# A change to a kernel

A Trainium2 kernel in raw Bass. Each change is traced through the code before it is run; then its result is given, and at the end why.

## The inputs

From the reference program:

~~~python
kernel_name = 'mk_adaln_d2_jaxref_r4_1e0c80'
~~~

The reference program's inputs, by name, type and shape:

~~~text
L0_attn_x: float32 [2, 2048, 256]
L0_attn_Wqkv: float32 [256, 768]
L0_attn_Wproj: float32 [256, 256]
L0_attn_lambda_q1: float32 [128]
L0_attn_lambda_k1: float32 [128]
L0_attn_lambda_q2: float32 [128]
L0_attn_lambda_k2: float32 [128]
L0_ffn_W: float32 [256, 256]
L0_ffn_b: float32 [256]
L0_ffn_V_r: float32 [256, 32]
L0_ffn_C: float32 [256, 32]
L0_c: float32 [2, 256]
L0_wmod: float32 [256, 1536]
L1_attn_w_qkv: float32 [384, 256]
L1_attn_w_out: float32 [256, 128]
L1_attn_b_out: float32 [256]
L1_ffn_attn_mask: bool [1024, 1024]
L1_ffn_Wg: float32 [256, 16]
L1_ffn_Wq: float32 [16, 256, 64]
L1_ffn_bq: float32 [16, 64]
L1_ffn_Wkv: float32 [16, 256, 128]
L1_ffn_bkv: float32 [16, 128]
L1_ffn_Wo: float32 [16, 64, 256]
L1_ffn_bo: float32 [256]
L1_ffn_ln_g: float32 [256]
L1_ffn_ln_b: float32 [256]
L1_c: float32 [2, 256]
L1_wmod: float32 [256, 1536]
~~~

## The kernel

This version passes the check below. Parts that the changes do not touch are left out, as marked.

~~~python
import math
from contextlib import ExitStack
import numpy as np
import concourse.bass as bass
from concourse import mybir
ALU = mybir.AluOpType
ACT = mybir.ActivationFunctionType
AX = mybir.AxisListType
F32 = mybir.dt.float32
BF16 = mybir.dt.bfloat16
P = 128
B, S, D = 2, 2048, 256
HD = 16
KV = 8
QH = 4
GROUPS = B * KV
ROWS = S // KV
C = 512
NJ = S // C
TB = C // P
HALF = P // 2
PARTS_Q = ((0, 0, 1, 1), (0, 2))
PARTS_K = ((0, 1, 0, 1), (2, 0))
SMALL = HD * len(PARTS_Q[1])
SMALL_ALL = SMALL + 2
# ... lines 26 to 29 left out
INNER = 128
# ... lines 31 to 33 left out
STEPS = len(B_STEPS)
# ... lines 35 to 37 left out
A_UNITS = [(j, t, c, hp) for j in range(NJ) for t in range(TB) for c in range(j + 1) for hp in range(QH // 2)]
UNITS = len(A_UNITS)
SIDES = (1, 0)
# ... lines 41 to 47 left out
    return min(at for _, at, _ in B_STEPS[s][1])
def masked(u):
    j, _, c, hp = A_UNITS[u]
    return c == j and hp == 0
def width_a(u):
    j, t, c, _ = A_UNITS[u]
# ... lines 54 to 56 left out
PREP_AT = {4: ("N", 0), **{6 + w: ("W", w) for w in range(WPARTS)}}
# ... lines 58 to 73 left out
    ends, done, other, k = [], 0, 0, 0
# ... lines 75 to 88 left out
LAST_STEP = STEPS * GROUPS
# ... lines 90 to 102 left out
        what, k = PREP_AT[s]
        out.append((what, {"N": 1, "W": WPARTS}[what] * (g + 2) + k))
    return out
TAIL = LAST_STEP + LAG + 1
USES = [use for n in range(TAIL) for use in uses_at(n)]
SLOTS = [slot for n in range(TAIL) for slot in [("B", n, h) for h in range(QH) if n < LAST_STEP] + uses_at(n)]
# ... lines 109 to 122 left out
def upto(count):
    return count.i * count.turns + count.n if isinstance(count, Turns) else count
LEAD_TURN = {A_LAST[j] + 4: j for j in NEXT}
HEAD_DMAS = QH + 1
BLOCKS = 2 * D // HD
# ... lines 128 to 130 left out
ROW_MODS = [(0, 0, (2, 5), 0), (0, 1, (2, 5), 0), (1, 0, (2, 3), 2), (1, 0, (4, 5), 4), (1, 1, (2, 3), 2), (1, 1, (4, 5), 4)]
def layer0_attention(nc, sems, keep, x, Wqkv, lq1, lk1, lq2, lk2, c0, wmod0, c1, wmod1):
    ident, mask_a, colmod, rowmod, attn = keep
    with ExitStack() as ctx:
        def sb(name, shape, dt=F32):
            return ctx.enter_context(nc.sbuf_tensor(name, shape, dt))
        def ps(name, shape, dt=F32):
            return ctx.enter_context(nc.psum_tensor(name, shape, dt))
        def sem(name):
            return sems.enter_context(nc.semaphore(name))
# ... lines 141 to 155 left out
        mv = sb("mv", [P, 2, 2])
# ... lines 157 to 188 left out
        scratch = [nc.dram_tensor(f"scratch{i}", [ROWS * 3 * D], F32, kind="Internal").ap() for i in range(2)]
# ... lines 190 to 194 left out
        ln_step, m_step, m_negated, o_inverted = sem("ln_step"), sem("m_step"), sem("m_negated"), sem("o_inverted")
# ... lines 196 to 220 left out
        block = ctx.enter_context(nc.Block())
# ... lines 222 to 438 left out
            def centre(n):
                dve.wait_ge(rstd_ready, upto(n + 1))
                if not (isinstance(n, int) and n == 0):
                    dve.wait_ge(hT_ready, upto(2 * n))
                dve.tensor_scalar(xhat[:, 0, :], xg[:, 0, :], mv[:, 0, 0:1], rstd[:, 0:1], ALU.subtract, ALU.mult)
                dve.tensor_scalar(xhat[:, 1, :], xg[:, 1, :], mv[:, 1, 0:1], rstd[:, 1:2], ALU.subtract, ALU.mult) \
                    .then_inc(xhat_ready, 1)
# ... lines 446 to 513 left out
            def invert(n):
                dve.wait_ge(o_taken, n + 1)
                if n:
                    dve.wait_ge(o_scaled, n)
                dve.reciprocal(o_rl[:, :, :], o_rows[:, :].rearrange("p (t h e) -> p t h e", t=TB, h=QH)[:, :, :, HD]) \
                    .then_inc(o_inverted, 1)
# ... lines 520 to 598 left out
            def exponential(n, h):
                at = first_col(n % STEPS)
                act.wait_ge(b_scored, QH * n + h + 1)
                if h == 0:
                    act.wait_ge(pv_done, START + max(n - P_RING + 1, 0))
                act.activation(probs[:, n % P_RING, h, at:C], b_bank[bank_no(("B", n, h))][:, at:C], ACT.Exp, scale=HD ** -0.5) \
                    .then_inc(b_exped, 1)
# ... lines 606 to 635 left out
        def _(pe):
# ... lines 637 to 678 left out
            def wait_for_bank(slot):
                if SLOT_NO[slot] >= B_RING:
                    was = SLOTS[SLOT_NO[slot] - B_RING]
                    if was[0] == "B":
                        pe.wait_ge(b_exped, START + QH * was[1] + was[2] + 1)
                    else:
                        emptied(*was)
# ... lines 686 to 733 left out
            def score(n, h, n2):
                par, (j, pieces) = n // STEPS % 2, B_STEPS[n % STEPS]
                slot, top = ("B", n, h), (HALF, SMALL_ALL)[n2]
                rows = slice(HALF * (h % 2), HALF * (h % 2) + top)
# ... lines 738 to 790 left out
            for n in range(TAIL):
                g, s = n // STEPS, n % STEPS
                ahead = list(units(n)) if n < LAST_STEP else []
                if n < LAST_STEP and s in J_FIRST:
                    pe.wait_ge(m_rows_in, 16 * QH * (NJ * g + J_FIRST.index(s) + 1))
                if any(u % UNITS == 0 for u in ahead):
                    pe.wait_ge(packs_in, 16 * PACK_DMAS * (ahead[-1] // UNITS + 1))
                if n < LAST_STEP:
                    two_heads(n, 0, ahead[0] if ahead else None)
                if LAG <= n < LAST_STEP + LAG:
                    meet_v(n - LAG)
                if n < LAST_STEP:
                    two_heads(n, 1, ahead[1] if len(ahead) > 1 else None)
                for use in uses_at(n):
                    wait_for_bank(use)
                    (what, k), bank = use, b_bank[bank_no(use)]
                    if what == "N":
                        turn_rows(k, bank)
                    if what == "W":
                        project(k // WPARTS, k % WPARTS, bank)
                    if what == "M":
                        turn_maxima(k, bank)
                    if what == "O":
# ... lines 814 to 820 stand in the diff
            return ctx.enter_context(nc.sbuf_tensor(name, shape, dt))
        def sem(name):
            return sems.enter_context(nc.semaphore(name))
        wp = sb("wp", [P, 2, D])
        wp_g = sb("wp_g", [P, B, 2, D])
        f_in = sb("f_in", [P, 2, D])
        fv_in = sb("fv_in", [P, 2, 32])
        fc_in = sb("fc_in", [P, 2, 32])
        fvT = sb("fvT", [32, 2, P])
        fcT = sb("fcT", [32, 2, P])
        w_eff = sb("w_eff", [P, B, 2, D])
        wq_in = sb("wq_in", [P, 3, D])
# ... lines 833 to 842 left out
        st = sb("st", [P, 2, B, 2, 6])
        mv = sb("mv2", [P, 2, B, 2, 2])
        ve = sb("ve", [P, 2, B, 2])
        rs = sb("rs", [P, 2, B, 2])
        half = sb("half", [P, 2])
        eps = sb("eps", [P, 2])
        bank = [[ctx.enter_context(nc.psum_tensor(f"bank{b}{n}", [P, C], F32)) for n in range(4)] for b in range(B)]
# ... lines 850 to 854 left out
        f_turned, f_taken, f_made, x2_made, h_turned, h_taken = (sem("f_turned"), sem("f_taken"), sem("f_made"), sem("x2_made"),
                                                                sem("h_turned"), sem("h_taken"))
        ln_step = [[sem(f"ln_step{n}{b}") for b in range(B)] for n in range(2)]
        ve_made = [[sem(f"ve_made{n}{b}") for b in range(B)] for n in range(2)]
        rs_made = [[sem(f"rs_made{n}{b}") for b in range(B)] for n in range(2)]
        xh_made = [[sem(f"xh_made{n}{b}") for b in range(B)] for n in range(2)]
        NB = S // ROWS
        GATED = 14
        def run(eng, turn):
            turn(0, True, False, False)
            turn(1, True, True, False)
            turn(2, True, True, True)
            with eng.Fori(3, NB - 1) as n:
                turn(Turns(n), True, True, True)
            turn(NB - 1, True, True, True)
            turn(NB, False, True, True)
            turn(NB + 1, False, False, True)
        def wait_over(eng, s, count):
            if not (isinstance(count, int) and count <= 0):
                eng.wait_ge(s, upto(count))
        block = ctx.enter_context(nc.Block())
        @block.sync
        def _(sp):
            sp.dma_start(wp[:, :, :], Wproj.rearrange("(k p) n -> p k n", p=P)).then_inc(w_loaded, 16)
            sp.dma_start(f_in[:, :, :], fW.rearrange("(k p) n -> p k n", p=P)).then_inc(w_loaded, 16)
            sp.dma_start(fv_in[:, :, :], fV.rearrange("(k p) n -> p k n", p=P)).then_inc(w_loaded, 16)
            sp.dma_start(fc_in[:, :, :], fC.rearrange("(k p) n -> p k n", p=P)).then_inc(w_loaded, 16)
            sp.dma_start(wq_in[:, :, :], w_qkv.rearrange("(k p) n -> p k n", p=P)).then_inc(w_loaded, 16)
            sp.dma_start(wo_in[:, :, :], w_out.rearrange("(k p) n -> p k n", p=P)).then_inc(w_loaded, 16)
            for k, v in enumerate((fb, b_out, ln_g, ln_b)):
                sp.dma_start(rows_in[:, k, :], v.rearrange("(o n) -> o n", o=1).broadcast_to([P, D])).then_inc(w_loaded, 16)
            for b in range(B):
# ... lines 887 to 892 stand in the diff
            pool.memset(eps[:, :], EPS).then_inc(half_set, 1)
            pool.wait_ge(half_set, 2)
            def deviation(n, which, b):
                pool.wait_ge(ln_step[which][b], upto(8 * n + 8))
                pool.tensor_tensor(ve[:, which, b, :], mv[:, which, b, :, 1], eps[:, :], ALU.add).then_inc(ve_made[which][b], 1)
                pool.wait_ge(ve_made[which][b], upto(n + 1))
                pool.tensor_tensor(rs[:, which, b, :], ve[:, which, b, :], half[:, :], ALU.pow).then_inc(rs_made[which][b], 1)
            def turn(n, a, bb, c):
                if a:
                    for b in range(B):
                        deviation(n, 0, b)
                if bb:
                    for b in range(B):
                        deviation(n - 1, 1, b)
                if a:
                    pool.wait_ge(gated, GATED)
                    for b in range(B):
                        pool.wait_ge(x1_made, upto(2 * n + b + 1))
                        wait_over(pool, x2_made, 2 * n + b - 1)
                        pool.tensor_tensor(x1b[:, b, :, :], x1[:, b, :, :], f_bias[:, b, :].unsqueeze(1).broadcast_to([P, 2, D]),
                                           ALU.add).then_inc(x1b_made, 1)
            run(pool, turn)
        @block.vector
        def _(dve):
# ... lines 917 to 939 left out
            def moments(n, which, b, src, made):
                dve.wait_ge(made, upto(2 * n + b + 1))
                for k in range(2):
                    dve.bn_stats(st[:, which, b, k, :], src(k)).then_inc(ln_step[which][b], 2)
                dve.wait_ge(ln_step[which][b], upto(8 * n + 4))
                for k in range(2):
                    dve.bn_aggr(mv[:, which, b, k, :], st[:, which, b, k, :]).then_inc(ln_step[which][b], 2)
            def centre(n, which, b, src, used):
                dve.wait_ge(rs_made[which][b], upto(n + 1))
                wait_over(dve, used, 2 * n + b - 1)
                for k in range(2):
                    ins = dve.tensor_scalar(xh[:, which, b, k, :], src(k), mv[:, which, b, k, 0:1], rs[:, which, b, k:k + 1],
                                            ALU.subtract, ALU.mult)
                ins.then_inc(xh_made[which][b], 1)
            def turn(n, a, bb, c):
                slot = lambda m, b: x2[:, bass.ds(upto(m), 1), b, :, :].rearrange("p m k d -> p (m k) d")
# ... lines 956 to 977 left out
            def stage(n):
                for b in range(B):
                    for t in range(2):
                        ins = act.activation(o_in[:, b, t, :].rearrange("p (g e) -> p g e", g=KV).unsqueeze(2),
                                             attn[:, KV * b:KV * (b + 1), bass.ds(upto(2 * n + t), 1), :], ACT.Copy)
                    ins.then_inc(o_copied, 1)
# ... lines 984 to 1014 left out
        def _(pe):
# ... lines 1016 to 1029 left out
            for k in range(2):
                for o in range(2):
                    cols = bank[1][k][:, P * o:P * (o + 1)]
# ... lines 1033 to 1037 left out
            def turn(n, a, bb, c):
# ... lines 1039 to 1073 left out
                if c:
                    m = n - 2
                    for b in range(B):
                        pe.wait_ge(xh_made[1][b], upto(m + 1))
                        wait_over(pe, h_taken, 2 * m + b - 1)
                        for k in range(2):
                            for cc in range(2):
                                ins = pe.transpose(bank[b][2][:, P * (2 * k + cc):P * (2 * k + cc + 1)],
                                                   xh[:, 1, b, cc, P * k:P * (k + 1)], ident[:, :])
                        ins.then_inc(h_turned, 1)
                if bb:
                    m = n - 1
                    for b in range(B):
                        pe.wait_ge(f_taken, upto(2 * m + b + 1))
                        wait_over(pe, x2_made, 2 * m + b - 1)
                        for cc in range(2):
                            for k in range(2):
                                ins = pe.matmul(bank[b][1][:, D * cc:D * (cc + 1)], fT[:, b, k, cc, :], w_eff[:, b, k, :],
# ... lines 1092 to 1115 stand in the diff
        banks = ([score_banks[:, C * n:C * (n + 1)] for n in range(5)] + [t[:, :] for t in turn_bank]
# ... lines 1117 to 1134 stand in the diff
            first = 0 if u % 2 == 0 else 5 - chunks[u]
            return score_banks[:, C * first:C * (first + chunks[u])]
        def width(u, g):
            return min(C, P * (TASKS[u][1] + 1) - C * g)
# ... lines 1139 to 1167 stand in the diff
                                    qkT[:, b, 1, C * g:C * g + w], start=True, stop=True)
                ins.then_inc(scored, 1)
            def wait_for_bank(turn):
# ... lines 1171 to 1215 stand in the diff
                w, scores = P * (TASKS[u][1] + 1), region(u)
# ... lines 1217 to 1462 stand in the diff
        def sb(name, shape):
            return ctx.enter_context(nc.sbuf_tensor(name, shape, F32))
        ident = sb("ident", [P, P])
        mask_a = sb("mask_a", [P, C])
        colmod = sb("colmod", [P, 6, 2, B])
        rowmod = sb("rowmod", [P, 6, B, D])
        attn = sb("attn", [P, GROUPS, S // P, 2 * HD])
        layer0_attention(nc, sems, (ident, mask_a, colmod, rowmod, attn), x, Wqkv, lq1, lk1, lq2, lk2, c0, wmod0, c1, wmod1)
        x2 = sb("x2", [P, KV, B, 2, D])
        h1T = sb("h1T", [P, B, 2, S])
# ... lines 1473 to 1485 stand in the diff
def kernel(**inputs):
    import concourse.bacc as bacc
    from concourse.bass_utils import run_bass_kernel_spmd
    nc = bacc.Bacc("TRN2", target_bir_lowering=False, num_devices=1)
    arrays, args = {}, []
    for name in _INS:
        a = np.ascontiguousarray(inputs[name])
        arrays[f"in_{name}"] = a
        args.append(nc.dram_tensor(f"in_{name}", a.shape, mybir.dt.from_np(a.dtype), kind="ExternalInput").ap())
    out = nc.dram_tensor("out_0", (B, S, D), F32, kind="ExternalOutput").ap()
    adaln_kernel(nc, *args, out)
    r = run_bass_kernel_spmd(nc, [arrays], core_ids=[0])
    return r.results[0]["out_0"]
~~~

## The check

Each version is built for the chip and then run in the instruction-level simulator with its race detector on. The run must end, and the outputs must be finite and agree with the reference within bounds. A version can fail by a data race, a semaphore race, a deadlock, NaN or inf, wrong values, a read of memory that it has not written, or a refusal by the build. The simulator fills memory that was never written with NaN and refuses most reads of bytes that still belong to an earlier tile.

## Change 1, to the kernel above

~~~diff
--- before.py
+++ after.py
@@ -814,7 +814,7 @@
                         turn_output(k, bank)
                 for u in ahead[2:]:
                     score_maxima(u)
-def layer0_out(nc, sems, keep, x, Wproj, fW, fb, fV, fC, w_qkv, w_out, b_out, ln_g, ln_b):
+def layer0_out(nc, sems, keep, x2_rows, x2_out, x, Wproj, fW, fb, fV, fC, w_qkv, w_out, b_out, ln_g, ln_b):
     ident, colmod, rowmod, attn, x2, h1T, w1T, woT, last_rows = keep
     with ExitStack() as ctx:
         def sb(name, shape, dt=F32):
@@ -887,6 +887,10 @@
                 for k in range(2):
                     sp.dma_start(x2[:, :, b, k, :], x[b, P * NB * k:P * NB * (k + 1), :].rearrange("(c n) d -> c n d", n=NB)) \
                         .then_inc(x_in, 16)
+            for n in range(NB):
+                for b in range(B):
+                    sp.wait_ge(x2_made, 2 * n + b + 1)
+                    sp.dma_start(x2_rows[b].rearrange("(k c n) d -> c k n d", c=P, n=NB)[:, :, n, :], x2[:, n, b, :, :]).then_inc(x2_out, 16)
         @block.gpsimd
         def _(pool):
             pool.memset(half[:, :], -0.5).then_inc(half_set, 1)
@@ -1092,24 +1096,41 @@
                                                 start=k == 0, stop=k == 1)
                         ins.then_inc(f_made, 1)
             run(pe, turn)
-def layer1_attention(nc, sems, keep, aoT, v1):
-    ident, h1T, w1T, tri = keep
+def layer1(nc, sems, keep, x2_rows, x2_out, out):
+    ident, h1T, w1T, tri, rowmod, woT, last_rows, pT_long, pT_short, v1 = keep
     with ExitStack() as ctx:
         def sb(name, shape, dt=F32):
             return ctx.enter_context(nc.sbuf_tensor(name, shape, dt))
         def sem(name):
             return sems.enter_context(nc.semaphore(name))
         NT = S // P
-        PT_RING = 4
+        QUADS = [(0, 0), (0, 1), (1, 0), (1, 1), (0, 2), (0, 3), (1, 2), (1, 3)]
+        TASKS = [(b, t) for b, i in QUADS for t in (NT - 1 - 2 * i, 2 * i, NT - 2 - 2 * i, 2 * i + 1)]
+        N = len(TASKS)
+        chunks = [-(-(t + 1) // TB) for _, t in TASKS]
+        before = [sum(chunks[:u]) for u in range(N + 1)]
+        UNITS_1 = [tuple(sorted((4 * q + s, 4 * q + s + 2), key=lambda u: TASKS[u][1])) for q in range(len(QUADS)) for s in range(2)]
+        NU = len(UNITS_1)
+        X_RING = 6
+        H_RING = 4
         qkT = sb("qkT", [P, B, 2, S])
         p1 = sb("p1", [P, 2, S])
-        pT = sb("pT", [P, PT_RING, C])
-        mx = sb("mx", [P, 2])
-        nm = sb("nm", [P, 2])
-        ls = sb("ls", [P, 2, NJ])
-        total = sb("total", [P, 2])
-        rl = sb("rl", [P, 2])
-        ao = sb("ao_rows", [P, 2, P])
+        mx = sb("mx", [P, N])
+        nm = sb("nm", [P, N])
+        ls = sb("ls", [P, NU, 2])
+        rl = sb("rl", [P, NU, 2])
+        aoT = sb("aoT", [P, 2, 2 * P])
+        xr = sb("xr", [P, X_RING, 2, D])
+        hr = sb("hr", [P, H_RING, 2, D])
+        st = sb("st3", [P, 2, 2, 2, 6])
+        mv = sb("mv3", [P, 2, 2, 2, 2])
+        ve = sb("ve3", [P, 2, 2])
+        rs = sb("rs3", [P, 2, 2, 2])
+        minus = sb("minus", [P, 2, 2])
+        shift = sb("shift", [P, 2, 2, 2])
+        half = sb("half3", [P, 2])
+        eps = sb("eps3", [P, 2])
+        zero = sb("zero", [P, 2])
         score_banks = ctx.enter_context(nc.psum_tensor("score_banks", [P, 5 * C], F32))
         turn_bank = [ctx.enter_context(nc.psum_tensor(f"turn_bank{n}", [P, C], F32)) for n in range(2)]
         out_bank = ctx.enter_context(nc.psum_tensor("out_bank", [P, C], F32))
@@ -1117,18 +1138,22 @@
                  + [out_bank[:, :]])
         filled, taken_a, taken_d = sem("filled"), sem("taken_a"), sem("taken_d")
         scored, masked, maxed, negated, exped = sem("scored"), sem("masked"), sem("maxed"), sem("negated"), sem("exped")
-        summed, inverted, turned, taken = sem("summed"), sem("inverted"), sem("turned1"), sem("taken")
-        multiplied, ao_scaled, ao_turned, ao_taken = sem("multiplied"), sem("ao_scaled"), sem("ao_turned"), sem("ao_taken")
+        inverted, turned, taken, multiplied, ao_taken = (sem("inverted"), sem("turned1"), sem("taken"), sem("multiplied"),
+                                                         sem("ao_taken"))
+        consts, xb_made, projected, x3_made, x3b_made = (sem("consts3"), sem("xb_made"), sem("projected"), sem("x3_made"),
+                                                         sem("x3b_made"))
+        hn_made, hs_made, h2_made, yn_made, yg_made, res_made = (sem("hn_made"), sem("hs_made"), sem("h2_made"), sem("yn_made"),
+                                                                 sem("yg_made"), sem("res_made"))
+        ln_stats, ln_done = [sem(f"ln3_stats{n}") for n in range(2)], [sem(f"ln3_done{n}") for n in range(2)]
+        dev_step, shift_made = [sem(f"dev3_step{n}") for n in range(2)], [sem(f"shift_made{n}") for n in range(2)]
+        xr_in, stored = [sem(f"xr_in{n}") for n in range(X_RING)], [sem(f"stored{n}") for n in range(X_RING)]
         FILLS = [(b, w, c) for b in range(B) for w in range(3) for c in range(NJ)]
-        TASKS = [(b, t) for big in range(NT - 1, NT // 2 - 1, -1) for b in range(B) for t in (big, NT - 1 - big)]
-        N = len(TASKS)
-        chunks = [-(-(t + 1) // TB) for _, t in TASKS]
-        before = [sum(chunks[:u]) for u in range(N + 1)]
-        GROUPS_OF_KEYS = [(u, g) for u in range(N) for g in range(chunks[u])]
+        UPFRONT = len(FILLS)
+        LATER = {u: range(UPFRONT + 2 * u, UPFRONT + 2 * u + 2) for u in range((len(FILLS) - UPFRONT) // 2)}
+        SLOTS = N + 6
         TURNS = []
-        for n, (u, g) in enumerate(GROUPS_OF_KEYS):
-            TURNS += [("keys", n)] + ([("output", u - 1)] if g == chunks[u] - 1 and u else [])
-        TURNS.append(("output", N - 1))
+        for u in range(N):
+            TURNS += [("keys", before[u] + g) for g in range(chunks[u])] + [("fill", f) for f in LATER.get(u, ())]
         def bank_of(turn):
             return turn_bank[TURNS.index(turn) % 2]
         def region(u):
@@ -1139,29 +1164,59 @@
         def into(fill):
             b, w, c = fill
             return qkT[:, b, w, C * c:C * (c + 1)] if w < 2 else v1[:, b, TB * c:TB * (c + 1), :].rearrange("p t d -> p (t d)")
+        def unit_of(u):
+            return 2 * (u // 4) + u % 2
+        def second_task(r):
+            return 4 * (r // 2) + r % 2 + 2
+        def due(v, lag):
+            return [r for r in range(NU) if second_task(r) + lag == v]
+        def pT(r):
+            return (pT_long, pT_short)[r % 2][:, (r // 2) % 2, :, :]
         block = ctx.enter_context(nc.Block())
+        @block.sync
+        def _(sp):
+            def rows(r, mem):
+                b, t = TASKS[UNITS_1[r][0]]
+                return mem[b, P * t:P * (t + 2), :].rearrange("(k p) d -> p k d", p=P)
+            def load(r):
+                if r >= X_RING:
+                    sp.wait_ge(stored[r % X_RING], 16 * (r // X_RING))
+                sp.dma_start(xr[:, r % X_RING, :, :], rows(r, x2_rows)).then_inc(xr_in[r % X_RING], 16)
+            sp.wait_ge(x2_out, 16 * B * KV)
+            for r in range(X_RING - 1):
+                load(r)
+            for r in range(NU):
+                sp.wait_ge(res_made, r + 1)
+                sp.dma_start(rows(r, out), xr[:, r % X_RING, :, :]).then_inc(stored[r % X_RING], 16)
+                if r + X_RING - 1 < NU:
+                    load(r + X_RING - 1)
+            for n in range(X_RING):
+                sp.wait_ge(stored[n], 16 * len(range(n, NU, X_RING)))
         @block.tensor
         def _(pe):
-            for n, (b, w, c) in enumerate(FILLS):
-                if n >= 8:
-                    pe.wait_ge((taken_a, taken_d)[n % 2], (n - 8) // 2 + 1)
+            def fill(n, bank):
+                b, w, c = FILLS[n]
                 if w < 2:
                     for k in range(2):
-                        ins = pe.matmul(banks[n % 8], w1T[:, k, P * w:P * (w + 1)], h1T[:, b, k, C * c:C * (c + 1)],
+                        ins = pe.matmul(bank, w1T[:, k, P * w:P * (w + 1)], h1T[:, b, k, C * c:C * (c + 1)],
                                         start=k == 0, stop=k == 1)
                 else:
                     for t in range(TB):
                         for k in range(2):
                             at = C * c + P * t
-                            ins = pe.matmul(banks[n % 8][:, P * t:P * (t + 1)], h1T[:, b, k, at:at + P], w1T[:, k, 2 * P:3 * P],
+                            ins = pe.matmul(bank[:, P * t:P * (t + 1)], h1T[:, b, k, at:at + P], w1T[:, k, 2 * P:3 * P],
                                             start=k == 0, stop=k == 1)
                 ins.then_inc(filled, 1)
-            pe.wait_ge(taken_a, len(FILLS) // 2)
-            pe.wait_ge(taken_d, len(FILLS) // 2)
+            for n in range(UPFRONT):
+                if n >= 8:
+                    pe.wait_ge((taken_a, taken_d)[n % 2], (n - 8) // 2 + 1)
+                fill(n, banks[n % 8])
+            pe.wait_ge(taken_a, UPFRONT // 2)
+            pe.wait_ge(taken_d, UPFRONT // 2)
             def score(u):
                 b, t = TASKS[u]
                 if u >= 2:
-                    pe.wait_ge(exped, before[u - 1])
+                    pe.wait_ge(exped, u - 1)
                 for g in range(chunks[u]):
                     w = width(u, g)
                     ins = pe.matmul(region(u)[:, C * g:C * g + w], qkT[:, b, 0, P * t:P * (t + 1)],
@@ -1171,45 +1226,59 @@
                 at = TURNS.index(turn) - 2
                 if at >= 0:
                     what, k = TURNS[at]
-                    pe.wait_ge(taken if what == "keys" else ao_taken, k + 1)
-            def turn(n):
-                u, g = GROUPS_OF_KEYS[n]
-                pe.wait_ge(exped, n + 1)
+                    if what == "keys":
+                        pe.wait_ge(taken, k + 1)
+                    else:
+                        pe.wait_ge((taken_a, taken_d)[k % 2], k // 2 + 1)
+            def turn(u, g):
+                n = before[u] + g
+                pe.wait_ge(exped, u + 1)
                 wait_for_bank(("keys", n))
                 for k in range(width(u, g) // P):
                     at = C * g + P * k
                     ins = pe.transpose(bank_of(("keys", n))[:, P * k:P * (k + 1)], p1[:, u % 2, at:at + P], ident[:, :])
                 ins.then_inc(turned, 1)
-            def multiply(n):
-                u, g = GROUPS_OF_KEYS[n]
-                b, t = TASKS[u]
-                pe.wait_ge(taken, n + 1)
-                if g == 0 and u:
-                    pe.wait_ge(ao_scaled, u)
-                for k in range(width(u, g) // P):
-                    kt = TB * g + k
-                    ins = pe.matmul(out_bank[:, 0:P], pT[:, n % PT_RING, P * k:P * (k + 1)], v1[:, b, kt, :],
-                                    start=kt == 0, stop=kt == t)
-                ins.then_inc(multiplied, 1)
-            def turn_ao(u):
-                pe.wait_ge(ao_scaled, u + 1)
-                wait_for_bank(("output", u))
-                pe.transpose(bank_of(("output", u))[:, 0:P], ao[:, u % 2, :], ident[:, :]).then_inc(ao_turned, 1)
+            def multiply(r):
+                low, high = UNITS_1[r]
+                b, t = TASKS[low]
+                pe.wait_ge(taken, before[max(low, high) + 1])
+                if r:
+                    pe.wait_ge(ao_taken, r)
+                    pe.wait_ge(x3_made, 2 * r)
+                for kt in range(t + 1):
+                    pe.matmul(out_bank[:, 0:2 * P], v1[:, b, kt, :], pT(r)[:, kt, :], start=kt == 0, stop=False)
+                pe.matmul(out_bank[:, P:2 * P], v1[:, b, t + 1, :], pT(r)[:, t + 1, P:2 * P], start=False, stop=True) \
+                    .then_inc(multiplied, 1)
+            def project(r, k):
+                b = TASKS[UNITS_1[r][0]][0]
+                pe.wait_ge(ao_taken, r + 1)
+                if r:
+                    pe.wait_ge(x3_made, 2 * r)
+                pe.matmul(out_bank[:, D * (1 - k):D * (2 - k)], aoT[:, r % 2, P * k:P * (k + 1)], woT[:, b, :], start=True, stop=True) \
+                    .then_inc(projected, 1)
             score(0)
             score(1)
-            for n, (u, g) in enumerate(GROUPS_OF_KEYS):
-                turn(n)
-                if n:
-                    multiply(n - 1)
-                if g == 0 and u + 2 < N:
-                    score(u + 2)
-                if g == chunks[u] - 1 and u:
-                    turn_ao(u - 1)
-            multiply(len(GROUPS_OF_KEYS) - 1)
-            turn_ao(N - 1)
+            for u in range(SLOTS):
+                if u < N:
+                    turn(u, 0)
+                    if u + 2 < N:
+                        score(u + 2)
+                    if chunks[u] > 1:
+                        turn(u, 1)
+                for r in due(u, 2):
+                    for k in range(2):
+                        project(r, k)
+                if u < N:
+                    for g in range(2, chunks[u]):
+                        turn(u, g)
+                for r in due(u, 1):
+                    multiply(r)
+                for n in LATER.get(u, ()):
+                    wait_for_bank(("fill", n))
+                    fill(n, bank_of(("fill", n))[:, :])
         @block.vector
         def _(dve):
-            for n in range(1, len(FILLS), 2):
+            for n in range(1, UPFRONT, 2):
                 dve.wait_ge(filled, n + 1)
                 dve.tensor_copy(into(FILLS[n]), banks[n % 8]).then_inc(taken_d, 1)
             def maximum(u):
@@ -1217,246 +1286,152 @@
                 dve.wait_ge(scored, u + 1)
                 dve.tensor_tensor(scores[:, w - P:w], scores[:, w - P:w], tri, ALU.add).then_inc(masked, 1)
                 dve.wait_ge(masked, u + 1)
-                dve.tensor_reduce(mx[:, u % 2:u % 2 + 1], scores[:, 0:w], AX.X, ALU.max).then_inc(maxed, 1)
+                dve.tensor_reduce(mx[:, u:u + 1], scores[:, 0:w], AX.X, ALU.max).then_inc(maxed, 1)
                 dve.wait_ge(maxed, u + 1)
-                if u >= 2:
-                    dve.wait_ge(exped, before[u - 1])
-                dve.tensor_scalar(nm[:, u % 2:u % 2 + 1], mx[:, u % 2:u % 2 + 1], -(INNER ** -0.5), None, ALU.mult).then_inc(negated, 1)
-            def invert(u):
-                dve.wait_ge(exped, before[u + 1])
-                dve.tensor_reduce(total[:, u % 2:u % 2 + 1], ls[:, u % 2, 0:chunks[u]], AX.X, ALU.add).then_inc(summed, 1)
-                dve.wait_ge(summed, u + 1)
-                dve.reciprocal(rl[:, u % 2:u % 2 + 1], total[:, u % 2:u % 2 + 1]).then_inc(inverted, 1)
-            def scale(u):
-                dve.wait_ge(multiplied, before[u + 1])
-                dve.wait_ge(inverted, u + 1)
-                if u >= 2:
-                    dve.wait_ge(ao_turned, u - 1)
-                dve.tensor_scalar(ao[:, u % 2, :], out_bank[:, 0:P], rl[:, u % 2:u % 2 + 1], None, ALU.mult).then_inc(ao_scaled, 1)
+                dve.tensor_scalar(nm[:, u:u + 1], mx[:, u:u + 1], -(INNER ** -0.5), None, ALU.mult).then_inc(negated, 1)
+            def moments(which, r, src, made, count):
+                dve.wait_ge(made, count)
+                for k in range(2):
+                    dve.bn_stats(st[:, which, r % 2, k, :], src[:, k, :]).then_inc(ln_stats[which], 1)
+                dve.wait_ge(ln_stats[which], 2 * r + 2)
+                if r >= 2:
+                    dve.wait_ge(shift_made[which], r - 1)
+                for k in range(2):
+                    dve.bn_aggr(mv[:, which, r % 2, k, :], st[:, which, r % 2, k, :]).then_inc(ln_done[which], 1)
+            def add_attention(r):
+                dve.wait_ge(exped, max(UNITS_1[r]) + 1)
+                dve.reciprocal(rl[:, r, :], ls[:, r, :]).then_inc(inverted, 1)
+                dve.wait_ge(inverted, r + 1)
+                dve.wait_ge(xb_made, r + 1)
+                for k in range(2):
+                    dve.wait_ge(projected, 2 * r + k + 1)
+                    dve.scalar_tensor_tensor(out=xr[:, r % X_RING, k, :], in0=out_bank[:, D * (1 - k):D * (2 - k)], scalar=rl[:, r, k:k + 1],
+                                             in1=xr[:, r % X_RING, k, :], op0=ALU.mult, op1=ALU.add).then_inc(x3_made, 1)
+                moments(0, r, xr[:, r % X_RING, :, :], x3_made, 2 * r + 2)
+            def add_shift(r):
+                h = hr[:, r % H_RING, :, :]
+                b = TASKS[UNITS_1[r][0]][0]
+                dve.wait_ge(hs_made, r + 1)
+                dve.tensor_tensor(h, h, rowmod[:, 3, b, :].unsqueeze(1).broadcast_to([P, 2, D]), ALU.add).then_inc(h2_made, 1)
+                moments(1, r, h, h2_made, r + 1)
+            def add_branch(r):
+                dve.wait_ge(yg_made, r + 1)
+                dve.wait_ge(x3b_made, r + 1)
+                dve.tensor_tensor(xr[:, r % X_RING, :, :], xr[:, r % X_RING, :, :], hr[:, r % H_RING, :, :], ALU.add) \
+                    .then_inc(res_made, 1)
             maximum(0)
             maximum(1)
-            for u in range(N):
-                invert(u)
-                if u:
-                    scale(u - 1)
+            for u in range(SLOTS):
                 if u + 2 < N:
                     maximum(u + 2)
-            scale(N - 1)
+                for r in due(u, 2):
+                    add_attention(r)
+                for r in due(u, 4):
+                    add_shift(r)
+                for r in due(u, 6):
+                    add_branch(r)
+                for n in LATER.get(u, ()):
+                    if n % 2:
+                        dve.wait_ge(filled, n + 1)
+                        dve.tensor_copy(into(FILLS[n]), bank_of(("fill", n))[:, :]).then_inc(taken_d, 1)
         @block.scalar
         def _(act):
-            for n in range(0, len(FILLS), 2):
+            for n in range(0, UPFRONT, 2):
                 act.wait_ge(filled, n + 1)
                 act.activation(into(FILLS[n]), banks[n % 8], ACT.Copy).then_inc(taken_a, 1)
-            def exponential(u, g):
-                w = width(u, g)
-                if g == 0:
-                    act.wait_ge(negated, u + 1)
-                    if u >= 2:
-                        act.wait_ge(turned, before[u - 1])
-                        act.wait_ge(inverted, u - 1)
-                act.activation(p1[:, u % 2, C * g:C * g + w], region(u)[:, C * g:C * g + w], ACT.Exp, bias=nm[:, u % 2:u % 2 + 1],
-                               scale=INNER ** -0.5, accum_out=ls[:, u % 2, g:g + 1]).then_inc(exped, 1)
-            def take(n):
-                u, g = GROUPS_OF_KEYS[n]
-                w = width(u, g)
+            def exponential(u):
+                r, w = unit_of(u), P * (TASKS[u][1] + 1)
+                k = UNITS_1[r].index(u)
+                act.wait_ge(negated, u + 1)
+                if u >= 2:
+                    act.wait_ge(turned, before[u - 1])
+                act.activation(p1[:, u % 2, 0:w], region(u)[:, 0:w], ACT.Exp, bias=nm[:, u:u + 1], scale=INNER ** -0.5,
+                               accum_out=ls[:, r, k:k + 1]).then_inc(exped, 1)
+            def take(u, g):
+                n, w, r = before[u] + g, width(u, g), unit_of(u)
+                k = UNITS_1[r].index(u)
                 act.wait_ge(turned, n + 1)
-                if n >= PT_RING:
-                    act.wait_ge(multiplied, n - PT_RING + 1)
-                act.activation(pT[:, n % PT_RING, 0:w], bank_of(("keys", n))[:, 0:w], ACT.Copy).then_inc(taken, 1)
-            def take_ao(u):
-                b, t = TASKS[u]
-                act.wait_ge(ao_turned, u + 1)
-                act.activation(aoT[:, b, :, HD * t:HD * (t + 1)].rearrange("p n c -> p c n"),
-                               bank_of(("output", u))[:, 0:P].rearrange("p (c n) -> p c n", c=HD), ACT.Copy).then_inc(ao_taken, 1)
-            for g in range(chunks[0]):
-                exponential(0, g)
-            for u in range(N):
-                ahead = chunks[u + 1] if u + 1 < N else 0
-                for g in range(max(chunks[u], ahead)):
-                    if g < chunks[u]:
-                        take(before[u] + g)
-                    if g < ahead:
-                        exponential(u + 1, g)
-                if u:
-                    take_ao(u - 1)
-            take_ao(N - 1)
-def layer1_out(nc, sems, keep, aoT, out):
-    rowmod, x2, woT, last_rows = keep
-    with ExitStack() as ctx:
-        def sb(name, shape, dt=F32):
-            return ctx.enter_context(nc.sbuf_tensor(name, shape, dt))
-        def sem(name):
-            return sems.enter_context(nc.semaphore(name))
-        NB = S // ROWS
-        one = sb("one", [1, P])
-        ao = sb("ao", [P, B, D])
-        x3 = sb("x3", [P, B, 2, D])
-        hn = sb("hn", [P, B, 2, D])
-        hs = sb("hs", [P, B, 2, D])
-        h2 = sb("h2", [P, B, 2, D])
-        yn = sb("yn", [P, B, 2, D])
-        yg = sb("yg", [P, B, 2, D])
-        st = sb("st3", [P, 2, B, 2, 6])
-        mv = sb("mv3", [P, 2, B, 2, 2])
-        ve = sb("ve3", [P, 2, B, 2])
-        rs = sb("rs3", [P, 2, B, 2])
-        half = sb("half3", [P, 2])
-        eps = sb("eps3", [P, 2])
-        zero = sb("zero", [P, 2])
-        minus = sb("minus", [P, 2, B, 2])
-        shift = sb("shift", [P, 2, B, 2])
-        res = sb("res", [P, B, 2, D])
-        bank = [ctx.enter_context(nc.psum_tensor(f"o_bank{b}", [P, C], F32)) for b in range(B)]
-        consts, staged, projected, x3_made, x3b_made = (sem("consts3"), sem("staged"), sem("projected"), sem("x3_made"),
-                                                        sem("x3b_made"))
-        ln_step = [[sem(f"s3_{n}{b}") for b in range(B)] for n in range(2)]
-        ve_made = [[sem(f"ve3_{n}{b}") for b in range(B)] for n in range(2)]
-        rs_made = [[sem(f"rs3_{n}{b}") for b in range(B)] for n in range(2)]
-        hn_made, hs_made, h2_made, yn_made, res_made = (sem("hn_made"), sem("hs_made"), sem("h2_made"), sem("yn_made"),
-                                                        sem("res_made"))
-        yg_made, stored = [sem(f"yg_made{b}") for b in range(B)], [sem(f"stored{b}") for b in range(B)]
-        block = ctx.enter_context(nc.Block())
-        def run(eng, turn):
-            turn(0, True, False, False)
-            turn(1, True, True, False)
-            turn(2, True, True, True)
-            with eng.Fori(3, NB - 1) as n:
-                turn(Turns(n), True, True, True)
-            turn(NB - 1, True, True, True)
-            turn(NB, False, True, True)
-            turn(NB + 1, False, False, True)
-        def wait_over(eng, s, count):
-            if not (isinstance(count, int) and count <= 0):
-                eng.wait_ge(s, upto(count))
-        def slot(n, b):
-            return x2[:, bass.ds(upto(n), 1), b, :, :].rearrange("p m k d -> p (m k) d")
-        def gain(eng, m, b):
-            eng.wait_ge(yn_made, upto(2 * m + b + 1))
-            wait_over(eng, res_made, 2 * m + b - 1)
-            eng.tensor_tensor(yg[:, b, :, :], yn[:, b, :, :], last_rows[:, 1, b, :].unsqueeze(1).broadcast_to([P, 2, D]),
-                              ALU.mult).then_inc(yg_made[b], 1)
-        @block.sync
-        def _(sp):
-            def store(n):
-                for b in range(B):
-                    sp.wait_ge(res_made, upto(2 * n + b + 1))
-                    sp.dma_start(out[b].rearrange("(k c n) d -> c k n d", c=P, n=NB)[:, :, bass.ds(upto(n), 1), :]
-                                 .rearrange("c k n d -> c (k n) d"), res[:, b, :, :]).then_inc(stored[b], 16)
-            with sp.Fori(0, NB) as n:
-                store(Turns(n))
-            for b in range(B):
-                sp.wait_ge(stored[b], 16 * NB)
-        @block.scalar
-        def _(act):
-            def centre(n, which, b, dst, src, done):
-                act.wait_ge(rs_made[which][b], upto(n + 1))
+                if r >= 4:
+                    act.wait_ge(multiplied, r - 3)
+                act.activation(pT(r)[:, TB * g:TB * g + w // P, P * k:P * (k + 1)],
+                               bank_of(("keys", n))[:, 0:w].rearrange("p (j q) -> p j q", q=P), ACT.Copy).then_inc(taken, 1)
+            def take_ao(r):
+                act.wait_ge(multiplied, r + 1)
+                if r >= 2:
+                    act.wait_ge(projected, 2 * r - 2)
+                act.activation(aoT[:, r % 2, :], out_bank[:, 0:2 * P], ACT.Copy).then_inc(ao_taken, 1)
+            def centre(which, r, dst, src, done):
+                act.wait_ge(shift_made[which], r + 1)
                 for k in range(2):
-                    ins = act.activation(dst[:, b, k, :], src[:, b, k, :], ACT.Identity, bias=shift[:, which, b, k:k + 1],
-                                         scale=rs[:, which, b, k:k + 1])
+                    ins = act.activation(dst[:, k, :], src[:, k, :], ACT.Identity, bias=shift[:, which, r % 2, k:k + 1],
+                                         scale=rs[:, which, r % 2, k:k + 1])
                 ins.then_inc(done, 1)
-            def stage(n):
-                for b in range(B):
-                    wait_over(act, projected, 2 * n + b - 1)
-                    act.activation(ao[:, b, :].unsqueeze(1), aoT[:, b, bass.ds(upto(n), 1), :], ACT.Copy).then_inc(staged, 1)
-            stage(0)
-            def turn(n, a, bb, c):
-                if a and (not isinstance(n, int) or n + 1 < NB):
-                    stage(n + 1)
-                if a:
-                    for b in range(B):
-                        wait_over(act, hs_made, 2 * n + b - 1)
-                        centre(n, 0, b, hn, x3, hn_made)
-                if bb:
-                    for b in range(B):
-                        wait_over(act, yg_made[b], n - 1)
-                        centre(n - 1, 1, b, yn, h2, yn_made)
-            run(act, turn)
-        @block.tensor
-        def _(pe):
-            pe.wait_ge(consts, 4)
-            def turn(n, a, bb, c):
-                if a:
-                    for b in range(B):
-                        pe.wait_ge(staged, upto(2 * n + b + 1))
-                        wait_over(pe, x3_made, 2 * n + b - 1)
-                        for k in range(2):
-                            cols = bank[b][:, D * k:D * (k + 1)]
-                            pe.matmul(cols, ao[:, b, P * k:P * (k + 1)], woT[:, b, :], start=True, stop=False)
-                            ins = pe.matmul(cols, one[0:1, :], last_rows[0:1, 0, b, :], start=False, stop=True)
-                        ins.then_inc(projected, 1)
-            run(pe, turn)
+            exponential(0)
+            act.wait_ge(x2_out, 16 * B * KV)
+            for u in range(SLOTS):
+                if u < N:
+                    take(u, 0)
+                if u + 1 < N:
+                    exponential(u + 1)
+                for r in due(u, 3):
+                    if r >= H_RING:
+                        act.wait_ge(res_made, r - H_RING + 1)
+                    centre(0, r, hr[:, r % H_RING, :, :], xr[:, r % X_RING, :, :], hn_made)
+                for r in due(u, 5):
+                    centre(1, r, hr[:, r % H_RING, :, :], hr[:, r % H_RING, :, :], yn_made)
+                if u < N:
+                    for g in range(1, chunks[u]):
+                        take(u, g)
+                for r in due(u, 1):
+                    take_ao(r)
+                for n in LATER.get(u, ()):
+                    if n % 2 == 0:
+                        act.wait_ge(filled, n + 1)
+                        act.activation(into(FILLS[n]), bank_of(("fill", n))[:, :], ACT.Copy).then_inc(taken_a, 1)
         @block.gpsimd
         def _(pool):
             pool.memset(half[:, :], -0.5).then_inc(consts, 1)
-            pool.memset(one[:, :], 1.0).then_inc(consts, 1)
             pool.memset(eps[:, :], EPS).then_inc(consts, 1)
             pool.memset(zero[:, :], 0.0).then_inc(consts, 1)
-            pool.wait_ge(consts, 4)
-            def deviation(n, which, b):
-                pool.wait_ge(ln_step[which][b], upto(8 * n + 8))
-                pool.tensor_tensor(ve[:, which, b, :], mv[:, which, b, :, 1], eps[:, :], ALU.add).then_inc(ve_made[which][b], 1)
-                pool.tensor_tensor(minus[:, which, b, :], zero[:, :], mv[:, which, b, :, 0], ALU.subtract).then_inc(ve_made[which][b], 1)
-                pool.wait_ge(ve_made[which][b], upto(3 * n + 2))
-                pool.tensor_tensor(rs[:, which, b, :], ve[:, which, b, :], half[:, :], ALU.pow).then_inc(ve_made[which][b], 1)
-                pool.wait_ge(ve_made[which][b], upto(3 * n + 3))
-                pool.tensor_tensor(shift[:, which, b, :], minus[:, which, b, :], rs[:, which, b, :], ALU.mult) \
-                    .then_inc(rs_made[which][b], 1)
-            def turn(n, a, bb, c):
-                if a:
-                    for b in range(B):
-                        deviation(n, 0, b)
-                if bb:
-                    for b in range(B):
-                        deviation(n - 1, 1, b)
-                    gain(pool, n - 1, 0)
-                if a:
-                    for b in range(B):
-                        pool.wait_ge(hn_made, upto(2 * n + b + 1))
-                        wait_over(pool, h2_made, 2 * n + b - 1)
-                        pool.tensor_tensor(hs[:, b, :, :], hn[:, b, :, :], rowmod[:, 4, b, :].unsqueeze(1).broadcast_to([P, 2, D]),
-                                           ALU.mult).then_inc(hs_made, 1)
-            run(pool, turn)
-        @block.vector
-        def _(dve):
-            def moments(n, which, src, made):
-                for b in range(B):
-                    dve.wait_ge(made, upto(2 * n + b + 1))
-                    for k in range(2):
-                        dve.bn_stats(st[:, which, b, k, :], src[:, b, k, :]).then_inc(ln_step[which][b], 2)
-                for b in range(B):
-                    dve.wait_ge(ln_step[which][b], upto(8 * n + 4))
-                    for k in range(2):
-                        dve.bn_aggr(mv[:, which, b, k, :], st[:, which, b, k, :]).then_inc(ln_step[which][b], 2)
-            def turn(n, a, bb, c):
-                m, o = n - 1, n - 2
-                if a:
-                    for b in range(B):
-                        dve.wait_ge(projected, upto(2 * n + b + 1))
-                        wait_over(dve, hn_made, 2 * n + b - 1)
-                        wait_over(dve, x3b_made, 2 * n + b - 1)
-                        dve.tensor_tensor(x3[:, b, :, :], bank[b][:, :].rearrange("p (k d) -> p k d", k=2), slot(n, b), ALU.add) \
-                            .then_inc(x3_made, 1)
-                    moments(n, 0, x3, x3_made)
-                if c:
-                    for b in range(B):
-                        if b == 1:
-                            gain(dve, o, b)
-                        dve.wait_ge(yg_made[b], upto(n - 1))
-                        wait_over(dve, stored[b], 16 * o)
-                        dve.wait_ge(x3b_made, upto(2 * o + b + 1))
-                        dve.tensor_tensor(res[:, b, :, :], slot(o, b), yg[:, b, :, :], ALU.add).then_inc(res_made, 1)
-                if a:
-                    for b in range(B):
-                        dve.tensor_tensor(slot(n, b), x3[:, b, :, :], last_rows[:, 2, b, :].unsqueeze(1).broadcast_to([P, 2, D]),
-                                          ALU.add).then_inc(x3b_made, 1)
-                if bb:
-                    for b in range(B):
-                        dve.wait_ge(hs_made, upto(2 * m + b + 1))
-                        wait_over(dve, yn_made, 2 * m + b - 1)
-                        dve.tensor_tensor(h2[:, b, :, :], hs[:, b, :, :], rowmod[:, 3, b, :].unsqueeze(1).broadcast_to([P, 2, D]),
-                                          ALU.add).then_inc(h2_made, 1)
-                    moments(m, 1, h2, h2_made)
-            run(dve, turn)
+            pool.wait_ge(consts, 3)
+            def by_row(r, tile, row):
+                return tile, tile, row[:, TASKS[UNITS_1[r][0]][0], :].unsqueeze(1).broadcast_to([P, 2, D])
+            def add_bias(r):
+                pool.wait_ge(xr_in[r % X_RING], 16 * (r // X_RING + 1))
+                pool.tensor_tensor(*by_row(r, xr[:, r % X_RING, :, :], last_rows[:, 0, :, :]), ALU.add).then_inc(xb_made, 1)
+            def deviation(which, r):
+                i = r % 2
+                pool.wait_ge(ln_done[which], 2 * r + 2)
+                if r >= 2:
+                    pool.wait_ge((hn_made, yn_made)[which], r - 1)
+                pool.tensor_tensor(ve[:, which, :], mv[:, which, i, :, 1], eps[:, :], ALU.add).then_inc(dev_step[which], 1)
+                pool.tensor_tensor(minus[:, which, :], zero[:, :], mv[:, which, i, :, 0], ALU.subtract).then_inc(dev_step[which], 1)
+                pool.wait_ge(dev_step[which], 3 * r + 2)
+                pool.tensor_tensor(rs[:, which, i, :], ve[:, which, :], half[:, :], ALU.pow).then_inc(dev_step[which], 1)
+                pool.wait_ge(dev_step[which], 3 * r + 3)
+                pool.tensor_tensor(shift[:, which, i, :], minus[:, which, :], rs[:, which, i, :], ALU.mult).then_inc(shift_made[which], 1)
+            def scale(r):
+                pool.wait_ge(hn_made, r + 1)
+                pool.tensor_tensor(*by_row(r, hr[:, r % H_RING, :, :], rowmod[:, 4, :, :]), ALU.mult).then_inc(hs_made, 1)
+            def add_offset(r):
+                pool.wait_ge(hn_made, r + 1)
+                pool.tensor_tensor(*by_row(r, xr[:, r % X_RING, :, :], last_rows[:, 2, :, :]), ALU.add).then_inc(x3b_made, 1)
+            def gain(r):
+                pool.wait_ge(yn_made, r + 1)
+                pool.tensor_tensor(*by_row(r, hr[:, r % H_RING, :, :], last_rows[:, 1, :, :]), ALU.mult).then_inc(yg_made, 1)
+            for u in range(SLOTS):
+                for r in due(u, 1):
+                    add_bias(r)
+                for r in due(u, 3):
+                    scale(r)
+                for r in due(u, 5):
+                    gain(r)
+                for r in due(u, 2):
+                    deviation(0, r)
+                for r in due(u, 4):
+                    deviation(1, r)
+                for r in due(u, 3):
+                    add_offset(r)
 def adaln_kernel(nc, x, Wqkv, Wproj, lq1, lk1, lq2, lk2, fW, fb, fV, fC, c0, wmod0, w_qkv, w_out, b_out,
                  ln_g, ln_b, c1, wmod1, out):
     with ExitStack() as sems, ExitStack() as ctx:
@@ -1473,13 +1448,15 @@
         w1T = sb("w1T", [P, 2, 3 * INNER])
         woT = sb("woT", [P, B, D])
         last_rows = sb("last_rows", [P, 3, B, D])
-        layer0_out(nc, sems, (ident, colmod, rowmod, attn, x2, h1T, w1T, woT, last_rows), x, Wproj, fW, fb, fV, fC, w_qkv,
-                   w_out, b_out, ln_g, ln_b)
+        x2_rows = nc.dram_tensor("x2_rows", [B, S, D], F32, kind="Internal").ap()
+        x2_out = sems.enter_context(nc.semaphore("x2_out"))
+        layer0_out(nc, sems, (ident, colmod, rowmod, attn, x2, h1T, w1T, woT, last_rows), x2_rows, x2_out, x, Wproj, fW, fb, fV, fC,
+                   w_qkv, w_out, b_out, ln_g, ln_b)
         free = attn[:, :, :, :].rearrange("p g t e -> p (g t e)")
-        aoT = free[:, 0:B * S].rearrange("p (b n c) -> p b n c", b=B, n=KV)
+        pT_long = x2[:, :, :, :, :].rearrange("p n b k d -> p (n b k d)").rearrange("p (i t q) -> p i t q", i=2, q=2 * P)
+        pT_short = free[:, 0:B * S].rearrange("p (i t q) -> p i t q", i=2, q=2 * P)
         v1 = free[:, B * S:2 * B * S].rearrange("p (b t d) -> p b t d", b=B, t=S // P)
-        layer1_attention(nc, sems, (ident, h1T, w1T, mask_a[:, C - P:C]), aoT, v1)
-        layer1_out(nc, sems, (rowmod, x2, woT, last_rows), aoT, out)
+        layer1(nc, sems, (ident, h1T, w1T, mask_a[:, C - P:C], rowmod, woT, last_rows, pT_long, pT_short, v1), x2_rows, x2_out, out)
 _INS = ["L0_attn_x", "L0_attn_Wqkv", "L0_attn_Wproj", "L0_attn_lambda_q1", "L0_attn_lambda_k1", "L0_attn_lambda_q2",
         "L0_attn_lambda_k2", "L0_ffn_W", "L0_ffn_b", "L0_ffn_V_r", "L0_ffn_C", "L0_c", "L0_wmod", "L1_attn_w_qkv",
         "L1_attn_w_out", "L1_attn_b_out", "L1_ffn_ln_g", "L1_ffn_ln_b", "L1_c", "L1_wmod"]
~~~

### Trace

1. The hunks in order.
 - `layer0_out` gains `x2_rows`, `x2_out`. Its sync queue stores x2 to DRAM, one DMA per (n, b).
 - `layer1_attention` and `layer1_out` merge into `layer1`. TASKS are reordered in quads, with 16 units of two row tiles, rings `xr` (6) and `hr` (4), and new semaphores.
 - A sync block is added for loads and stores. PE gains `multiply(r)` and `project(r, k)`, both on `out_bank`.
 - DVE gains `add_attention`, `add_shift`, `add_branch`. Scalar exponentials cover a whole task. Pool takes bias, scale, gain and offset.
 - `adaln_kernel` lays `pT_long` over x2, and `pT_short` and `v1` over attn.

2. Are the overlays the right size? x2 holds 8·2·2·256 = 8192 elements, and pT_long is 2·16·256 = 8192. pT_short is 2·8·256 = 4096 = B·S, and v1 takes elements 4096 to 8191 of attn's 16·16·32 = 8192. Odd units pair t = 2i and 2i+1, at most 7, so 8 key tiles suffice. The sizes agree.

3. Can the scalar engine overwrite x2 while its store still reads? There are 8·2 = 16 stores of 16 each, 256 in all. `act.wait_ge(x2_out, 16 * B * KV)` asks for 256 before the first `take`. The sync queue makes the same wait before reading `x2_rows`. Each store first waits `x2_made` for 2n+b+1. Only the full total is awaited, so partial DMA increments do no harm. The row map `(k c n) d` matches the load map P·NB·k + NB·c + n. What increments `x2_made` is left out.

4. SBUF space. Tensors kept across the stages come to about 124.5 KB; qkT 32768, p1 16384, xr 12288, hr 8192, aoT 2048 and small tiles add about 72.5 KB. That is about 197,000 bytes of roughly 212,992 usable. It fits.

5. Score regions. Even u has 4, 4, then 3 chunks; odd u has 1, 1, then 2. At the change, u=15 holds bank 4 and u=16 takes banks 0 to 2 after `exped` 15, which covers u=14. u=17 takes banks 3 and 4 after `exped` 16, which covers u=15. `p1[:, u % 2]` is rewritten after `turned` reaches before[u-1], that is, all turns of u-2. No overlap is found.

6. Fills: UPFRONT = 24, so LATER is empty and TURNS holds only keys in order. Turn n waits `taken` n-1, which is the take of turn n-2. For pT, unit r waits `multiplied` r-3, which is unit r-4, the previous holder of the same half. Good at r=4 (1) and r=15 (12).

7. Does any queue block another for ever? Unit 0 has second task 2. Slot 3: PE runs multiply(0) and scalar ends with take_ao(0). Slot 4: PE does turn(4,0), score(6), turn(4,1), then project(0,·), needing `ao_taken` 1, already posted. DVE has maximum(6), then add_attention(0), needing xb_made 1 from pool slot 3. PE's multiply(1) needs x3_made 2, and scalar's take_ao(1) comes after. Slot 5: centre(0,0) needs pool's slot 4 deviation. A middle unit r=6 has second task 14: load(6) follows store(1) and res_made 2 in slot 9, well before add_bias in slot 15. The last unit, 15, has second task 31; its add_branch is in slot 37 and SLOTS = 38. No cycle appears.

8. Rings of the tail.
 - `hr`: centre waits res_made r-3, so add_branch(r-4) is finished.
 - `xr`: load(6) waits stored[0] 16. add_offset waits hn_made, so centre has read xr.
 - `mv`: bn_aggr for r waits shift_made r-1.
 - `minus[which]` is single. For odd r, scale(r-1) waits hn_made r in the same slot before deviation(0,r), and gain(r-1) does the same for deviation(1,r). These close the reuse.
 - `st`: add_shift(r-2), issued before add_attention(r), waits hs_made r-1, which follows ln_done of r-2.

9. Values. The transposed product gives [d, 256 queries]; projection is by `aoT[:, r % 2, P*k:...]`, and reciprocal sums are applied per row in `scalar_tensor_tensor`. That op has one PSUM tensor input and one SBUF tensor input, which is legal. Low rows never use key tile t+1, and the closing matmul touches only columns P:2P. `last_rows[:, 0]` is now read on all partitions where the old matmul used `last_rows[0:1, 0, ...]`; the lines that fill it are left out, so this stays open.

10. `out_bank`, a single 512-column bank. multiply(r) writes 0:256 after ao_taken r and x3_made 2r. take_ao follows `multiplied` r+1. project(r,0) writes 256:512 after ao_taken r+1, and project(r,1) writes 0:256. Their `start=True` clears only written bits, and no open group needs them. Data columns never cross.

11. Is the bank itself free while DVE reads it? PE issues project(r,0) with `.then_inc(projected, 1)`, then project(r,1) at once: its waits on ao_taken r+1 and x3_made 2r are already met. DVE's `dve.wait_ge(projected, 2 * r + k + 1)` with k=0, r=0 is met at projected = 1, when the first matmul completes. DVE then reads out_bank[:, 256:512] on 128 partitions. Meanwhile project(0,1) writes out_bank[:, 0:256] on the same 128 partitions.
 No wait holds project(0,1) until x3_made = 1, and none holds the DVE read until projected = 2. The Trainium skill's PSUM page says a TensorE write and a VectorE access to one bank and quadrant at once raise a collision even on disjoint columns, and that hardware does not arbitrate. The byte ranges are disjoint; the bank and quadrants are not.

12. Is some other wait closing that pair? Before the k=0 read DVE also waits `exped`, `inverted` and `xb_made`. These may delay it past the second matmul, but none derives from project(r,1). The pair is unordered for all 16 units. For k=1 the read waits projected 2r+2, which is closed. The next multiply waits x3_made, also closed.

13. Weighing. Loads, overlays, rings, queue order and arithmetic hold on the printed lines, with the filling of last_rows unseen. The one open pair is project(r,1) against the first read in add_attention(r), in a shared bank and first met at unit 0. A detector that works by bank would report it; one that compares only bytes would let it through. The forecast is a PSUM bank conflict, held with moderate confidence.

Verdict before the run: it fails with a data race (chance of passing: 42 in 100).

### Result

The version failed with a data race.

~~~text
PsumBankConflict: PSUM bank conflict (core 0): DVE READ(out_bank) and the earlier PE WRITE(out_bank) both use PSUM bank 7, partitions 0-31, and nothing orders them: the earlier instruction is PE instruction #12499 and engine DVE is only synchronized with PE instructions through #12498.
Prior Instruction I-34618 :  PE Matmult wait:S[ao_taken]>=1 out=[dt.float32@out_bank_set:[[512, 128], [1, 256]]] in=[dt.float32@woT_set:[[512, 128], [1, 256]], dt.float32@aoT_set+128:[[512, 128], [1, 128]]] start_tensor_calc=True stop_tensor_calc=True tile_size=(128, 128) tile_position=(0, 0)  update:S[projected]++1
Current Instruction I-35407 : DVE TensorScalarPtr wait:S[projected]>=1 out=[dt.float32@xr_set:[[3072, 128], [1, 256]]] in=[dt.float32@out_bank_set+256:[[512, 128], [1, 256]], dt.float32@rl_set:[[32, 128], [1, 1]], dt.float32@xr_set:[[3072, 128], [1, 256]]] op0=AluOpType.mult reverse0=False op1=AluOpType.add reverse1=False apply_transpose=False is_tensor_scalar_addr=False is_scalar_tensor_tensor=True is_tensor_tensor_scan=False negate_second_output=False  update:S[x3_made]++1
~~~

## Trying a fix

Step 11 found this fault: PE #12499 is `project(0, 1)`, and the DVE read at `out_bank_set+256` waits only `projected` 1, reached at #12498. In bank 7 the first read must wait for both products, `projected` 2r+2; project(r,1) needs nothing from that read.

~~~diff
--- before.py
+++ after.py
@@ -1304,6 +1304,6 @@
                 dve.wait_ge(inverted, r + 1)
                 dve.wait_ge(xb_made, r + 1)
+                dve.wait_ge(projected, 2 * r + 2)
                 for k in range(2):
-                    dve.wait_ge(projected, 2 * r + k + 1)
                     dve.scalar_tensor_tensor(out=xr[:, r % X_RING, k, :], in0=out_bank[:, D * (1 - k):D * (2 - k)], scalar=rl[:, r, k:k + 1],
                                              in1=xr[:, r % X_RING, k, :], op0=ALU.mult, op1=ALU.add).then_inc(x3_made, 1)
~~~

Both reads of `out_bank` now follow both products, and the next `multiply` still waits `x3_made` 2r+2, so the bank has one user at a time. No cycle is added: project(r,1) waits only `ao_taken` r+1 and `x3_made` 2r. The remaining risk is a fault that the early stop hid, in the rings or in the left-out filling of `last_rows`. Passing is likely. Chance of passing: 84 in 100.

The patched version passed the check.

The pass confirms that waiting `projected` 2r+2 before both reads closes the pair, and that no second fault stood behind it in this check; the patched version was not run on a chip. It cures the fault. It gives up only the overlap of the first half's add with project(r,1). Making project(r,1) wait `x3_made` 2r+1 would be another place, untested.

## Why change 1 failed

The Trainium skill's PSUM page gives the deciding rule: two engines on one bank and quadrant at once collide even at disjoint columns, with an error and mostly wrong reads. Before the change, `layer1_out` incremented `projected` once, after all the matmuls into `bank[b]`, and DVE waited for that before its single read of the bank. A chip would be harmed whenever the two overlap; not run there.

The trace in hindsight. The forecast was right. Steps 11 and 12 hold and decided it: they name the open pair and check that `exped`, `inverted` and `xb_made` do not depend on the second matmul. The result settles step 13's doubt whether the detector works by bank or by bytes: for two engines, here PE and DVE, in one PSUM bank and quadrant it works by bank. Step 9 left the filling of `last_rows` open and step 3 the increments of `x2_made`; both rest on left-out lines. The patched version leaves them unchanged and passed, so the check finds no fault there.

To carry over. When one PSUM bank is filled by two matmuls with an increment each, check that the reader of the first half is also ordered against the second matmul; disjoint columns of one bank and quadrant do not separate PE from DVE, nor any other two of PE, DVE and the scalar engine.
